# A change to a kernel

A Trainium2 kernel in raw Bass. Each change is traced through the code before it is run; then its result is given, and at the end why.

## The inputs

The reference program's inputs, by name, type and shape:

~~~text
x: float32 [6250, 256]
src: int32 [100000]
dst: int32 [100000]
edge_weight: float32 [100000]
L0_gnn_W_weight: float32 [256, 256]
L0_gnn_W_bias: float32 [256]
L0_ffn_W_ih: float32 [1024, 256]
L0_ffn_W_hh: float32 [1024, 256]
L0_ffn_b_ih: float32 [1024]
L0_ffn_b_hh: float32 [1024]
L0_ffn_W_lin: float32 [2, 256]
L0_ffn_b_lin: float32 [2]
L0_ffn_fw_att: float32 [1, 256]
L0_ffn_bw_att: float32 [1, 256]
~~~

## The kernel

This version passes the check below. Parts that the changes do not touch are left out, as marked.

~~~python
from contextlib import ExitStack
import concourse.bass as bass
from concourse import mybir
N, D, E = 6250, 256, 100000
P = 128
G4 = 4 * D
H = D // 2
EP = 125
EC = E // EP
EMPTY = 64 * P
SEGS, SEGL = 125, 50
NB = SEGL
CC = 16
CHUNKS = EC // CC
PORTIONS = (18, 32)
BB = NB
# ... lines 17 to 27 left out
TILES = (EP * CC * COLD + NB * (P - 1)) // P
FULL = -(-(EP * CC * PORTIONS[0] - NB * (P - 1)) // P)
TIL = (FULL, TILES - FULL)
TFROM = (0, FULL)
RUN = 510
TMAX = max(TIL)
RECS = tuple(-(-t // P) for t in TIL)
RROWS = 32 * P
HOTAT = TILES
LISTED = max(TILES, -(-(2 * EC + BB * CC) // 3))
RING = 16
HALF = 8
PACE = 10
WIDE = 2 * PACE
AHEAD = 4
HOTS = 8
HELD = 5
PSR = 4
WARM = 64
FIFTIETH, FRACTION = 5243, 18
LEAD = WARM - SEGL
LAG, FIRST = 3, 1
LOOK, PARTIAL = 8, 4
LOOK_1 = 12
XW = SEGS + 2
XC = 8 * XW
TOL = 2.0 ** -19
LEAVING = (0, 4, 12, 24, 37, NB)
# ... lines 56 to 62 stand in the diff
ENDING = HALVES // 2 - 1
ROWS_IN_A = {3: 1, 7: 2, 11: 3, 15: 4}
ROWS_IN_B = {5: 5, 9: 6, 14: 7, 18: 8, 23: 9}
INDEX_AT = 400
STEPS_A_PLACE = PACE + 1
LOADED = 12
TAB = FULL + 28 * PACE
ADDS = NB * STEPS_A_PLACE + RUN - NB * PACE
EPS = 1e-5
CLOSED = -1.0e4
def build(nc, A, out, slow_sweeps=SEGS, tol=TOL):
    f32, i32, u8 = mybir.dt.float32, mybir.dt.int32, mybir.dt.uint8
    u32 = mybir.dt.uint32
    bf16 = mybir.dt.bfloat16
    ALU = mybir.AluOpType
    ACT = mybir.ActivationFunctionType
    AX = mybir.AxisListType
    ds = bass.ds
    RMAX = bass.bass_isa.ReduceOp.max
    sup_d = nc.dram_tensor("support_scratch", [N, D], f32).ap()
    rec_d = nc.dram_tensor("record_scratch", [RROWS, 2 * BLK], f32).ap()
    rec_tiles = rec_d.rearrange("(t b) k -> t (b k)", b=P // BLK)
    xp_d = nc.dram_tensor("gate_input_scratch", [SEGL // 2, P, 2 * XC], f32).ap()
    with ExitStack() as ctx:
        def sb(name, shape, dt=f32):
            return ctx.enter_context(nc.sbuf_tensor(name, shape, dt))
        def pb(name, shape, dt=f32):
            return ctx.enter_context(nc.psum_tensor(name, shape, dt))
# ... lines 91 to 96 left out
        ident, iota, before, shift, ones = (consts[:, i, :] for i in range(5))
# ... lines 98 to 107 left out
        w_ih = sb("w_ih", [P, 2, G4])
# ... lines 109 to 118 left out
        late = listed[:].rearrange("p k t -> p (k t)")
# ... lines 120 to 146 left out
        pr = sb("pr", [P, 2, G4])
        gmax = sb("gmax", [P, 1])
        gall = sb("gall", [P, 1])
        flag = sb("flag", [1, 1], i32)
        gate = sb("gate", [SEGS, 2])
        flat_a = big_a[:].rearrange("p b f -> p (b f)")
        flat_c = big_c[:].rearrange("p b f -> p (b f)")
        flat_pr = pr[:].rearrange("p q f -> p (q f)")
        flat_w = w_ih[:].rearrange("p k f -> p (k f)")
        def at(home, first, rows, *dims, dt=f32):
            size = 1
            for n in dims:
                size *= n
            words = -(-size // 2) if dt == bf16 else size
            view = home[0:rows, first:first + words]
            if dt != f32:
                view = view.bitcast(dt)[:, 0:size]
            names = "abcde"[:len(dims)]
            spaced = " ".join(names)
            return view.rearrange(f"p ({spaced}) -> p {spaced}", **dict(zip(names, dims))) if len(dims) > 1 else view
        src_sb = at(flat_pr, 0, EP, EC, dt=i32)
        dst_sb = at(flat_pr, EC, EP, EC, dt=i32)
        bk = at(flat_pr, 2 * EC, EP, EC, dt=bf16)
        w_sb = at(late, 0, EP, EC)
        cum = at(late, EC, CHUNKS, BB * CC)
        posf = at(late, EC + BB * CC, EP, EC)
        bk_i = at(late, EC + BB * CC, EP, EC, dt=i32)
# ... lines 174 to 180 stand in the diff
        high_b = at(late, EC, CHUNKS, BB * CC, dt=bf16)
        tile_iota = tile_row[0:NB + 1, :]
        place_iota = at(xn[:].rearrange("p q f -> p (q f)"), 0, P, NB, CC, dt=bf16)
        oneh = at(flat_c, 0, P, HOTS, P)
        w_hh = at(flat_c, 1024, P, 2, G4)
        quad = at(flat_c, 4096, EP, CHUNKS, 4, CC)
        slot_h = at(flat_c, 7296, EP, 2, CC, P)
        tile_ge = at(flat_c, 2816, NB + 1, TILES)
        no_out = at(flat_c, 3584, SEGS, 2, D)
        slot_x = [at(flat_a, i * CC * P, EP, CC, P) for i in range(2)]
        HOMES = ((0, 30), (30, 43), (43, CHUNKS))
        ROWS = EP + 2
        masks = [at(home, first_word, ROWS, b - a, BB, CC, dt=bf16)
                 for (a, b), home, first_word in zip(HOMES, (flat_a, flat_c, flat_c), (0, 7296, 0))]
        def mask(k, n, rows=EP):
            home = [k < b for a, b in HOMES].index(True)
            first = HOMES[home][0]
            return masks[home][0:rows, k - first:k - first + n, :, :]
        ring = at(flat_a, 0, P, WIDE, D)
        col_v = at(flat_a, 4096, EP, 2, CC, 2, BLK)
        col_h = at(flat_a, 9728, EP, CC, BLK)
        rect = at(flat_a, 11136, P, -(-TMAX // P), 2 * P)
        rect_hot = at(flat_a, 12416, HOTT, 2 * P)
        hot_seg_1 = at(flat_c, 10240, P, 2, HOTP, P)
        hot_dst_1 = at(flat_c, 10752, P, 2, HOTP, HOTROWS)
        hot_sum = at(flat_c, 11072, HOTROWS, P)
        hot_sup = at(flat_c, 11200, HOTROWS, D)
        hot_w, hot_seg, hot_dst = (at(flat_c, 11456 + i * HOTT, P, HOTT) for i in range(3))
        hot_i, hot_l = (at(flat_c, 11456 + (3 + i) * HOTT, P, HOTT, dt=i32) for i in range(2))
        raw_s, raw_d = (at(flat_a, 4096 + i * EC, EP, EC, dt=i32) for i in range(2))
        raw_w, raw_f = (at(flat_a, 4096 + (2 + i) * EC, EP, EC) for i in range(2))
        redo_row = at(flat_a, 0, EP, D)
        redo_1 = at(flat_a, 256, EP, 2, P)
        seg_first = at(flat_a, 512, EP, SEGS)
        redo_key = at(flat_a, 640, EP, NB)
        redo_at = at(flat_a, 700, EP, 1, dt=u32)
        spread = at(flat_c, 1024, CHUNKS, SPREADS, SIDE, 2 * BB)
        pos_i, slot_i, line_i = (at(flat_a, 7296 + i * EC, EP, EC, dt=i32) for i in range(3))
        from_b, row_b = (at(flat_c, 3072 + i * SIDE * BB, P, SIDE, BB) for i in range(2))
        pack_i, low_i = (at(flat_a, 7296 + i * TMAX, P, TMAX, dt=i32) for i in range(2))
        act_if = at(flat_c, 4096, P, 2, 2, SEGS)
        prods = at(flat_c, 4600, P, 2, 2, SEGS)
        act_g = at(flat_c, 5100, P, 2, SEGS)
        c_s = at(flat_c, 5350, P, 2, 2, SEGS)
        act_o = at(flat_c, 5850, P, 2, SEGS)
        act_c = at(flat_c, 6100, P, 2, SEGS)
        h_s = at(flat_c, 6350, P, 2, 2, SEGS)
        start = at(flat_c, 6850, P, 2, 2, SEGS)
        gap = at(flat_c, 7350, P, 2, 2, SEGS - 1)
        back = [at(flat_c, 7850 + 130 * x, P, P + 1) for x in range(2)]
        run, diff, base, t_s, t_o, w_even, w_odd = (late[0:SEGS, i * D:(i + 1) * D] for i in range(7))
        runs_of = (run, late[0:SEGS, 7 * D:8 * D])
        total = base
        weighed = (w_even, w_odd)
        own = big_a[0:SEGS, :, :]
# ... lines 236 to 242 stand in the diff
        load_s = sem("load_sources")
        load_e = sem("load_edges")
        load_x = [sem(f"load_x{i}") for i in range(3)]
        zeroed = sem("zeroed")
        rec_zero = sem("records_zeroed")
        iota_r = sem("place_iota_ready")
        v = sem("vector_chain")
        masked = sem("bucket_masks_ready")
        counted = sem("chunk_counts_summed")
        cnt_r = sem("chunk_counts_ready")
        runs = sem("chunk_runs_summed")
        base_r = sem("chunk_bases_ready")
        digits = sem("base_digits_in_masks")
        ends_t = sem("ends_transposed")
        ge_done = sem("tile_compare_done")
        table_s = sem("tile_blocks_summed")
        table_t = sem("tile_blocks_taken")
        rank_p = sem("ranks_in_psum")
        rank_t = sem("ranks_taken")
        spread_r = sem("chunk_blocks_spread")
        wide_p = sem("chunk_blocks_in_psum")
        wide_t = sem("chunk_blocks_taken")
        where_r = sem("block_rows_ready")
        col_r = sem("column_onehots_ready")
        built = sem("chunk_onehots_ready")
        slots_r = sem("slot_distances_and_onehots_by_scalar")
# ... lines 269 to 344 left out
        redo_g = sem("redo_column_gathered")
        redo_d = sem("redo_keys_ready")
        redo_o = sem("redo_onehot_ready")
        redo_p = sem("redo_product_done")
        redo_a = sem("redo_product_added")
        segt = sem("segment_totals_ready")
        segp = sem("segment_prefix_done")
        res = sem("result_ready")
        out_s = sem("result_stored")
        block = ctx.enter_context(nc.Block())
        STEPS = WARM + SEGL
        STORES = (len(LEAVING) - 1) * 32
        def gates_home(q, x):
            return bank[2 - 2 * q + x]
        def cell_home(q):
            return bank[5 + q]
        def homes(x, q, far):
            if far:
                return (bank[4][:, x * 2 * SEGS:(x + 1) * 2 * SEGS].rearrange("p (c k) -> p c k", c=2),
                        gates_home(q, x)[:, 0:SEGS])
            return act_if[:, x, :, :], act_o[:, x, :]
        SUPPORT_STORES = [32 * ((-(-NB // STORED) + 1 - q) // 2) for q in range(2)]
        def wide_home(i):
            return bank[2 + i % 2] if i < SIDE else bank[0]
        def raw(t):
            return pr[0:SEGS, t // STORED % 2, t % STORED * D:(t % STORED + 1) * D]
        def scattered(k):
            return k * 16
        K0 = PORTIONS[0]
        HALVES_B = -(-TIL[0] // HALF)
        def chunk_at(t):
            return t // SPACING if t % SPACING == 0 and t // SPACING < PORTIONS[1] else None
        def by_scalar(k):
            return k < K0 and k % 3 == 2
        def redo_home(i):
            return bank[4 + 3 * i][0:SEGS, 0:D]
        def first_tile(it, q):
            return it * WIDE + (q - FIRST) * PACE
        def tiles_at(it, q):
            return max(0, min(PACE, RUN - first_tile(it, q))) if isinstance(it, int) else PACE
        POSITION = (0, 2, 3, 4, 5, 6, 7, 9, 10, 11)
        ADDS_BEFORE = (-3, -1, 0, 1, None, 2, 3, 5, 6, 7)
        def place_row(g, it, q, shift):
            if isinstance(g, int):
                return g + (SEGL - LEAD) if g < LEAD else g - LEAD
            return g + shift
        def slots_home(k):
            return slot_x[k // 3 % 2] if by_scalar(k) else slot_h[:, k % 2]
        PARTS = ((0, 112), (112, SEGS))
        EARLY = FORE + RANKING + MID
        @block.sync
        def _(sp):
            HOTC = HOT * CC
            HOTE = EP * HOTC
            def load_edges_of(tile, name, loaded):
                for a, b in PARTS:
                    sp.dma_start(tile[a:b, 0:EC - HOTC],
                                 A[name][HOTE:E].rearrange("(p c) -> p c", p=EP)[a:b, :]).then_inc(loaded, 16)
                sp.dma_start(tile[:, EC - HOTC:EC], A[name][0:HOTE].rearrange("(p c) -> p c", p=EP)).then_inc(loaded, 16)
            load_edges_of(src_sb, "src", load_s)
            sp.dma_start(consts[:], A["consts"].rearrange("k p f -> p k f")).then_inc(load_c, 16)
            load_edges_of(w_sb, "edge_weight", load_e)
# ... lines 407 to 448 left out
            with sp.Fori(0, LEAD // 2) as it:
                store_pair(it, it + (SEGL - LEAD) // 2)
            with sp.Fori(LEAD // 2, SEGL // 2 - 1) as it:
# ... lines 452 to 464 left out
            with sp.Fori(SEGL // 2 + 1, WARM // 2) as it:
                for q in range(2):
                    load_gate_input(it * 2 + q, it - LEAD // 2, q)
            with sp.Fori(WARM // 2, STEPS // 2) as it:
# ... lines 469 to 479 left out
            with sp.If(ok == 0):
# ... lines 481 to 485 left out
                with sp.Fori(0, SEGL // 2) as it:
                    store_pair(it + SEGL // 2, it)
                sp.wait_ge(st2, 16 * SEGL)
                with sp.Fori(0, slow_sweeps) as sweep:
                    with sp.Fori(0, SEGL // 2) as it:
# ... lines 491 to 497 left out
        def _(pool):
# ... lines 499 to 514 left out
            for k in range(K0):
                pool.wait_ge(where_r, k // SIDE + 1)
                add_blocks(k, where_b[:, k:k + 1])
                if EARLY + k < NB:
                    finish_support(EARLY + k)
            def gather(t):
                hh, j = t // HALF, t % HALF
                if j == 0:
                    pool.wait_ge(gst, hh + 1)
                pool.wait_ge(prod, t + RING - LOOK_1)
                pool.indirect_dma_start(
                    out=ring[:, t % RING, :], out_offset=None, in_=sup_d,
                    in_offset=bass.IndirectOffsetOnAxis(ap=stg_g[:, hh % 2, j:j + 1], axis=0)).then_inc(gat[t % RING], 16)
            def load_records(p):
                pool.wait_ge(table_t, 1)
                pool.wait_ge(scat, scattered(sum(PORTIONS[:p + 1])))
                if p > 0:
                    pool.wait_ge(turned, 2)
                pool.sem_inc(go, 1)
                for j in range(RECS[p]):
                    n, c = min(P, TIL[p] - j * P), p * RECS[0] + j
                    pool.indirect_dma_start(
                        out=rect[0:n, j, :], out_offset=None, in_=rec_tiles,
                        in_offset=bass.IndirectOffsetOnAxis(ap=rec_row[0:n, c:c + 1], axis=0)
                    ).then_inc(rec_h if j == 0 else rec_l, 16)
            load_records(0)
            for q in range(2):
                pool.wait_ge(st0[q], SUPPORT_STORES[q])
            def second_portion(k):
                pool.wait_ge(gi_r, k - K0 + 1)
                add_blocks(k, stg_i[:, k % 2:k % 2 + 1])
            for t in range(TIL[0]):
                gather(t)
                i = chunk_at(t + 1)
                if i is not None and i >= 3:
                    second_portion(K0 + i - 3)
            for i in range((TIL[0]) // SPACING - 2 if TIL[0] // SPACING < PORTIONS[1] else PORTIONS[1] - 3, PORTIONS[1]):
                second_portion(K0 + i)
            load_records(1)
            def gather_place(it, q):
                r = (q - FIRST) % 2
                pool.wait_ge(gst, it * 2 + (HALVES_B + q + 1 - FIRST))
                pool.sem_inc(go, 1)
                for n in range(tiles_at(it, q)):
                    s = (1 - r) * PACE + n
                    if n % PARTIAL == 0:
                        pool.wait_ge(prod, it * WIDE + (RING + TFROM[1] + (q - FIRST) * PACE + n - LOOK))
                        pool.sem_inc(go, 1)
                    pool.indirect_dma_start(
                        out=ring[:, s, :], out_offset=None, in_=sup_d,
                        in_offset=bass.IndirectOffsetOnAxis(ap=stg_g[:, r, n:n + 1], axis=0)).then_inc(gat[s], 16)
            gather_place(0, 1)
            with pool.Fori(1, ENDING) as it:
                for q in range(2):
                    gather_place(it, q)
            for q in range(2):
                if tiles_at(ENDING, q) > 0:
                    gather_place(ENDING, q)
            def output(j, n, q):
                w = weighed[q]
                pool.wait_ge(terms_r, n + 1)
                if not isinstance(n, int) or n > 0:
                    pool.wait_ge(o_v, n)
                G.tensor_tensor(runs_of[1 - q], runs_of[q], w, ALU.add).then_inc(run_s, 1)
                G.tensor_tensor(t_o, w, bw[0:SEGS, :], ALU.mult)
                G.tensor_tensor(t_s, runs_of[q], diff, ALU.mult).then_inc(step_t, 1)
                pool.wait_ge(step_t, n + 1)
# ... lines 582 to 588 left out
            with pool.Fori(1, SEGL // 2) as it:
# ... lines 590 to 595 left out
            with pool.If(ok == 0):
                with pool.Fori(0, EC) as c:
# ... lines 598 to 602 left out
                with pool.Fori(0, slow_sweeps) as sweep:
                    with pool.Fori(0, SEGL // 2) as it:
# ... lines 605 to 607 left out
        def _(act):
# ... lines 609 to 663 left out
            for k in range(2, K0, 3):
# ... lines 665 to 667 left out
            def stage_gather(tile0, q, count=HALF):
                nc.scalar.copy(stg_g[:, q, 0:count], row_of[:, ds(tile0, count)]).then_inc(gst, 1)
            def stage_rows(k):
                act.wait_ge(scat, scattered(k - 1))
                nc.scalar.copy(stg_i[:, k % 2:k % 2 + 1], where_b[:, k:k + 1]).then_inc(gi_r, 1)
            def stage_values(k):
                act.wait_ge(built, k - 1)
                nc.scalar.copy(bank[2 + k % 2][0:EP, 0:4 * CC], quad[:, k, :, :].rearrange("p v c -> p (v c)")
                               ).then_inc(val_p, 1)
            def copy_records(k):
                act.wait_ge(permed, k + 3)
                act.wait_ge(scat, scattered(k - 1))
                nc.scalar.copy(stg_r[:, k % 2, :].rearrange("p (r v) -> p v r", v=2),
                               bank[1][:, 0:2 * BLK].rearrange("p (v r) -> p v r", v=2)).then_inc(evac, 1)
            def stage_half(hh):
                if hh >= 2:
                    act.wait_ge(prod, RING + (hh - 1) * HALF)
                stage_gather(hh * HALF, hh % 2, min(HALF, TIL[0] - hh * HALF))
            act.wait_ge(unpacked, 1)
            stage_half(0)
            stage_half(1)
            act.wait_ge(unpacked, 2)
            for i in range(2):
                stage_values(K0 + i)
            act.wait_ge(where_r, SIDE)
            for t in range(1, TIL[0]):
                if t % HALF == 0 and t // HALF >= 2:
                    stage_half(t // HALF)
                i = chunk_at(t)
                if i is not None:
                    if i + 1 < PORTIONS[1] and i >= 1:
                        stage_values(K0 + i + 1)
                    if i >= 2:
                        copy_records(K0 + i - 2)
                        stage_rows(K0 + i - 2)
            for i in range(PORTIONS[1] - 2, PORTIONS[1]):
                copy_records(K0 + i)
                stage_rows(K0 + i)
            def take_input(j, q, x, free=None):
                act.wait_ge(pj2[x], j + 1)
                if free is not None:
                    act.wait_ge(seeded[x], free)
                    act.wait_ge(st2, j * 8 - q * 8)
                for c in range(4):
                    ins = nc.scalar.activation(gate_in[q][:, 4 * x + c, 2:XW], bank[2 + x][:, c * SEGS:(c + 1) * SEGS],
                                               ACT.Identity, bias=bias[:, 4 * x + c:4 * x + c + 1])
                ins.then_inc(xe_r[x], 1)
            def copy_input(j, q, first=False):
                copy_transposed(j, q, xt_p2, pj2[1], xt_r2, first, 2)
            def seed_half(q, x, w, b, home):
                nc.scalar.copy(bank[b + x][:, 0:4 * SEGS].rearrange("p (c k) -> p c k", c=4),
                               home[q][:, 4 * x:4 * x + 4, w:w + SEGS]).then_inc(seeded[x], 1)
            def seed_cells(u, pair, q, w):
                act.wait_ge(xp_l[q], pair * 16 - (SEGL // 2 * 16 - 16))
                for x in range(2):
                    act.wait_ge(a_o[x], u - 1)
                given = taken_in[q].rearrange("p (x c) k -> p x c k", x=2)
                nc.scalar.copy(cell_home(q)[:, 0:2 * SEGS].rearrange("p (x k) -> p x k", x=2),
                               given[:, :, 0, w:w + SEGS]).then_inc(seeded_g, 1)
            def seed_gates(u, pair, q, w, x, extra=0):
                act.wait_ge(xp_l[q], pair * 16 - (SEGL // 2 * 16 - 16))
                act.wait_ge(h_r[x], u + extra)
                given = taken_in[q].rearrange("p (x c) k -> p x c k", x=2)
                nc.scalar.copy(gates_home(q, x)[:, SEGS:4 * SEGS].rearrange("p (c k) -> p c k", c=3),
                               given[:, x, 1:4, w:w + SEGS]).then_inc(seeded[x], 1)
# ... lines 733 to 779 left out
            def place(it, q, w=0):
                h = 2 * it + q if isinstance(it, int) else HALVES + 1
                following = tiles_at(it + q, 1 - q) if isinstance(it, int) else PACE
                j, u = it * 2 + (q - LAG), it * 2 + (q - LAG - 1)
                if h > LAG + 1:
                    tanh_c(u - 1, 1 - q, 1)
                g = it * 2 + (q - FIRST)
                if h > FIRST and following > 0:
                    act.wait_ge(prod, it * WIDE + (RING + TFROM[1] + (q - FIRST) * PACE))
                    stage_gather(it * WIDE + (TFROM[1] + (q + 1 - FIRST) * PACE), (q + 1 - FIRST) % 2, following)
                if not isinstance(g, int) or g < NB:
                    act.wait_ge(sum_p, g + 1)
                    nc.scalar.copy(hot_sum[:, 0:SEGS], bank[5][0:HOTROWS, 0:SEGS]).then_inc(sum_r, 1)
                if h > LAG:
                    take_and_seed(u, q, w)
                    gates(u, q, 0)
                    if h == HALVES - 1:
                        copy_input(j, 1 - q)
                    gates(u, q, 1)
                if h >= LAG and h != HALVES - 1:
                    copy_input(j, 1 - q, h < LAG + 2)
                if h > LAG:
                    tanh_c(u, q, 0)
# ... lines 803 to 809 left out
            for h in range(FIRST, 2 * LAG):
                place(h // 2, h % 2)
            with act.Fori(LAG, (LEAD + LAG + 1) // 2) as it:
                for q in range(2):
                    place(it, q)
            with act.Fori((LEAD + LAG + 1) // 2, ENDING) as it:
                for q in range(2):
                    place(it, q, 1)
            for h in range(2 * ENDING, HALVES):
                place(h // 2, h % 2, 1)
# ... lines 820 to 831 left out
            with act.Fori(SEGL // 2, (WARM - 2) // 2) as it:
# ... lines 833 to 836 left out
            with act.Fori(WARM // 2, STEPS // 2 - 1) as it:
# ... lines 838 to 843 left out
            with act.If(ok == 0):
                with act.Fori(0, SEGL // 2) as it:
# ... lines 846 to 851 left out
                with act.Fori(0, slow_sweeps) as sweep:
# ... lines 853 to 856 left out
                    with act.Fori(0, SEGL // 2 - 1) as it:
# ... lines 858 to 863 left out
        def _(dve):
            count = [0]
            def link(ins):
                count[0] += 1
                ins.then_inc(v, 1)
                dve.wait_ge(v, count[0])
# ... lines 870 to 893 left out
            link(V.tensor_reduce(sums[:, 0:1], before, AX.X, ALU.add))
            link(V.tensor_scalar(block_no[:, 0:1], sums[:, 0:1], -1.0, float(P - 1), ALU.mult, ALU.add))
            split = float(K0)
# ... lines 897 to 918 left out
            hb = BB * CC // 2
            link(V.tensor_tensor_scan(cum[:, 0:hb], bank[0][0:CHUNKS, 0:hb], w_sb[0:CHUNKS, 0:hb], 0.0,
                                      ALU.add, ALU.bypass))
            link(V.tensor_tensor_scan(cum[:, hb:], bank[1][0:CHUNKS, 0:hb], w_sb[0:CHUNKS, 0:hb],
                                      cum[:, hb - 1:hb], ALU.add, ALU.bypass))
# ... lines 924 to 928 left out
            V.tensor_tensor(cum[:, 0:hb], cum[:, 0:hb], bank[0][0:CHUNKS, 0:hb], ALU.subtract)
            link(V.tensor_tensor(cum[:, hb:], cum[:, hb:], bank[1][0:CHUNKS, 0:hb], ALU.subtract))
# ... lines 931 to 991 left out
            link(V.tensor_scalar(until_1[:, 0:NB], runs_f, float(TIL[0]), None, ALU.min))
# ... lines 993 to 997 left out
            V.tensor_tensor(step_1[:, 0:NB], tiles_f, cnt, ALU.subtract).then_inc(ends_r, 1)
            link(V.tensor_tensor(hot_n, run_c[:, 1:BB + 1], run_c[:, 0:BB], ALU.subtract))
            link(V.tensor_tensor(hot_n, hot_n, bank[2][0:CHUNKS, 0:BB], ALU.add))
            link(V.tensor_scalar(hot_n, hot_n, hot_p, None, ALU.mult))
            link(V.tensor_reduce(over, hot_n, AX.X, ALU.max))
            link(V.tensor_scalar(blocks_n, blocks_n, float(P), None, ALU.is_gt))
            link(V.scalar_tensor_tensor(over, over, float(HOTP * P), blocks_n, ALU.is_gt, ALU.max))
            dve.wait_ge(ends_t, 1)
            link(V.tensor_copy(ends_col[:], bank[3][0:NB + 1, 0:8].rearrange("p (i e) -> p i e", e=2)[:, :, 0]))
            for p in range(2):
                ins = V.tensor_scalar(tile_ge[:, TFROM[p]:TFROM[p] + TIL[p]], tile_iota[:, 0:TIL[p]],
                                      ends_col[:, p:p + 1], None, ALU.is_ge)
            ins.then_inc(ge_done, 1)
            moments_of_x(1)
            spread_of_x(PIECES[1], BY_VECTOR)
            dve.wait_ge(table_s, 1)
            V.tensor_scalar(table[0:1, 0:FULL], bank[2][0:1, 0:FULL], float(SEGL - LEAD), float(D), ALU.add, ALU.mult)
            groups = (TAB - FULL) // PACE
            V.tensor_scalar(by_place[:, 0:groups, 0:PACE], bank[2][0:1, FULL:TAB].rearrange("o (g n) -> o g n", n=PACE),
                            float(SEGL - LEAD), float(D), ALU.add, ALU.mult)
            V.tensor_scalar(by_place[:, groups:, 0:PACE],
                            bank[3][0:1, 0:FULL + RUN - TAB].rearrange("o (g n) -> o g n", n=PACE),
                            float(SEGL - LEAD), float(D), ALU.add, ALU.mult)
            for p in range(2):
                for j in range(RECS[p]):
                    n, c = min(P, TIL[p] - j * P), p * RECS[0] + j
# ... lines 1024 to 1045 stand in the diff
                V.tensor_copy(quad[:, first:end, 2, :], columns(slot_i[:, a:b]))
                link(V.tensor_copy(quad[:, first:end, 3, :], columns(line_i[:, a:b])))
            firsts = ident[0:CHUNKS, 0:CHUNKS].rearrange("p (m o) -> p m o", o=1)
            def spread_blocks(i):
                m = i * SIDE
                if i >= SPREADS:
                    dve.wait_ge(wide_p, i - SPREADS + 1)
                V.tensor_tensor(
                    spread[:, i % SPREADS, :, :], several(block_c[:].rearrange("p x b -> p (x b)"), SIDE),
                    firsts[:, m:m + SIDE, :].broadcast_to([CHUNKS, SIDE, 2 * BB]), ALU.mult).then_inc(spread_r, 1)
            spread_blocks(0)
            numbers_of(0, PORTIONS[0])
            spread_blocks(1)
            def rows_of_blocks(i):
                dve.wait_ge(wide_p, i + 1)
                if i > 0:
                    dve.wait_ge(where_r, i)
                got = wide_home(i)[:, 0:SIDE * 2 * BB].rearrange("p (k x b) -> p k x b", k=SIDE, x=2)
                shape = [P, SIDE, BB]
                link(V.tensor_scalar(from_b, got[:, :, 0, :], block_no[:, 0:1], None, ALU.is_le))
                V.tensor_tensor(row_b, from_b, got[:, :, 1, :], ALU.mult).then_inc(wide_t, 1)
                dve.wait_ge(wide_t, i + 1)
                link(V.tensor_reduce(from_b[:, :, 0], row_b, AX.X, ALU.max))
                V.tensor_scalar(where_b[:, i * SIDE:(i + 1) * SIDE], from_b[:, :, 0], block_no[:, 0:1], None, ALU.add
                                ).then_inc(where_r, 1)
            def build(k):
                dve.wait_ge(permed, k + 1)
                if k < K0:
                    given = quad[:, k, :, :]
                else:
                    dve.wait_ge(val_p, k - (K0 - 1))
# ... lines 1077 to 1089 left out
            def copy_records(k):
                dve.wait_ge(permed, k + 3)
                if k >= 2:
                    dve.wait_ge(scat, scattered(k - 1))
                V.tensor_copy(stg_r[:, k % 2, :].rearrange("p (r v) -> p v r", v=2),
                              bank[k % 2][:, 0:2 * BLK].rearrange("p (v r) -> p v r", v=2)).then_inc(evac, 1)
# ... lines 1096 to 1107 left out
            def unpack_all(p):
                unpack(p, 0, P, 2 * p + 1, 1)
                unpack(p, P, TIL[p], 2 * p + 2, 0)
# ... lines 1111 to 1119 left out
            for k in range(K0):
                if k + 2 < K0:
# ... lines 1122 to 1124 left out
                copy_records(k)
            numbers_of(PORTIONS[0], CHUNKS)
# ... lines 1127 to 1148 left out
            link(V.tensor_scalar(limit[:], block_no[:, 0:1], float(PACE), float((LAG - FIRST) * PACE), ALU.mult, ALU.add))
# ... lines 1150 to 1153 left out
            link(V.tensor_reduce(hot_max[0:EP, 0:HOT], quad[:, COLD:CHUNKS, 0, :], AX.X, ALU.max))
            link(V.tensor_reduce(hot_max[0:EP, HOT:HOT + 1], hot_max[0:EP, 0:HOT], AX.X, ALU.max))
# ... lines 1156 to 1165 left out
            for t in range(TIL[0]):
                i = chunk_at(t)
                if i is not None:
                    build(K0 + i)
# ... lines 1170 to 1174 left out
                if t + AHEAD < TIL[0]:
# ... lines 1176 to 1181 left out
            def moments_of(j, q, row):
                dve.wait_ge(added, PSR + TFROM[1] + ADDS if isinstance(j, int) and (j + LAG - FIRST) * STEPS_A_PLACE > ADDS
                            else j * STEPS_A_PLACE + (PSR + TFROM[1] + (LAG - FIRST) * STEPS_A_PLACE))
# ... lines 1185 to 1260 left out
            def place(it, q, shift=0):
                h = 2 * it + q if isinstance(it, int) else HALVES
                first, count = first_tile(it, q), tiles_at(it, q)
                j, u, p = it * 2 + (q - LAG), it * 2 + (q - LAG - 1), 1 - q
                row = (row_of_place(j) if j >= 0 else 0) if isinstance(it, int) else j + shift
                scaling, stepping, leaving = h >= LAG, h > LAG, h > LAG + 1
# ... lines 1267 to 1391 left out
            for h in range(FIRST, 2 * LAG):
                place(h // 2, h % 2)
            turning = (LEAD + FIRST) // 2
            turned_to = (LEAD + LAG) // 2
            with dve.Fori(LAG, turning) as it:
                for q in range(2):
                    place(it, q, SEGL - LEAD)
            for it in range(turning, turned_to + 1):
                for q in range(2):
                    place(it, q)
            with dve.Fori(turned_to + 1, ENDING) as it:
                for q in range(2):
                    place(it, q, -LEAD)
            for h in range(2 * ENDING, HALVES):
                place(h // 2, h % 2)
# ... lines 1407 to 1445 left out
            with dve.Fori(SEGL // 2, WARM // 2) as it:
# ... lines 1447 to 1454 left out
            with dve.Fori(1, SEGL // 2) as it:
# ... lines 1456 to 1461 left out
            def gap_of_states():
                V.tensor_tensor(gap[:, 0, :, :], h_s[:, 0, :, 0:SEGS - 1], start[:, 0, :, 1:SEGS], ALU.subtract)
                link(V.tensor_tensor(gap[:, 1, :, :], c_s[:, 0, :, 0:SEGS - 1], start[:, 1, :, 1:SEGS], ALU.subtract))
                link(V.tensor_reduce(gmax[:], gap.rearrange("p s x k -> p (s x k)"), AX.X, ALU.max,
# ... lines 1466 to 1487 left out
            with dve.If(ok == 0):
# ... lines 1489 to 1494 left out
                with dve.Fori(0, EC) as c:
# ... lines 1496 to 1499 left out
                    with dve.Fori(0, NB // 2) as m:
# ... lines 1501 to 1509 left out
                dve.wait_ge(redo_a, EC * NB + 2)
                with dve.Fori(0, SEGL // 2) as it:
# ... lines 1512 to 1526 left out
                with dve.Fori(0, slow_sweeps) as sweep:
# ... lines 1528 to 1544 left out
                    with dve.Fori(1, SEGL // 2) as it:
# ... lines 1546 to 1555 left out
        def _(pe):
            mm = nc.tensor.matmul
            hb = BB * CC // 2
            for k in range(CHUNKS):
# ... lines 1560 to 1567 left out
                for y in range(2):
                    ins = mm(bank[y][0:CHUNKS, 0:hb], band[0:EP, CHUNKS - 1 - k:2 * CHUNKS - 1 - k],
                             m[:, y * hb:(y + 1) * hb], start=k == 0, stop=k == CHUNKS - 1)
# ... lines 1571 to 1592 left out
            cnt = tab[:, 0, :]
            for t in range(2):
                turn_rows(t)
            pe.wait_ge(cnt_r, 1)
            mm(bank[2][0:CHUNKS, 0:BB], earlier, cnt, start=True, stop=True)
            mm(bank[2][0:CHUNKS, P // 2:P // 2 + BB], first, cnt, start=True, stop=True)
            mm(bank[2][0:CHUNKS, P:P + BB], cold, cnt, start=True, stop=True).then_inc(runs, 1)
            for t in range(SOON):
                support(t)
            pe.wait_ge(ends_r, 1)
            for i in range(4):
                ins = mm(bank[3][0:NB + 1, 2 * i:2 * i + 2], quota[:, i, :], leader, start=True, stop=True)
            ins.then_inc(ends_t, 1)
            for t in range(SOON, FORE - 2):
                support(t)
            pe.wait_ge(ge_done, 1)
            mm(bank[2][0:1, 0:TAB], turn[:], tile_ge[0:NB, 0:TAB], start=True, stop=True)
            mm(bank[3][0:1, 0:TILES - TAB], turn[:], tile_ge[0:NB, TAB:TILES], start=True, stop=True)
            for p in range(2):
                for j in range(RECS[p]):
                    n, c, t = min(P, TIL[p] - j * P), p * RECS[0] + j, TFROM[p] + j * P
                    ins = mm(bank[3][0:n, INDEX_AT + 2 * c:INDEX_AT + 2 * c + 2], tile_ge[:, t:t + n], ends_col[:, 2:4],
                             start=True, stop=True)
            ins.then_inc(table_s, 1)
            for t in range(FORE - 2, FORE):
                support(t)
            def ranks(k):
# ... lines 1620 to 1626 stand in the diff
                pe.wait_ge(spread_r, i + 1)
                if 2 <= i < SIDE:
                    pe.wait_ge(wide_t, i - 1)
                if i >= SIDE:
                    pe.wait_ge(unpacked, 2)
                    pe.wait_ge(wide_t, i)
                mm(wide_home(i)[:, 0:SIDE * 2 * BB], ones[0:CHUNKS, :],
                   spread[:, i % SPREADS, :, :].rearrange("p k b -> p (k b)"), start=True, stop=True
                   ).then_inc(wide_p, 1)
            pe.wait_ge(table_t, 1)
            pe.wait_ge(digits, 16 * 2 * len(HOMES))
            for k in range(CHUNKS):
                ranks(k)
                if k % (CHUNKS // RANKING) == 1:
                    support(FORE + k // (CHUNKS // RANKING))
            for t in range(FORE + RANKING, EARLY):
                support(t)
            blocks_of(0)
            def permute(k, free, b):
                pe.wait_ge(built, k + 1)
                if by_scalar(k):
                    pe.wait_ge(slots_r, k // 3 * 2 + 2)
                pe.wait_ge(evac, free)
                for c in range(CC):
                    once = col_v[:, k % 2, c, :, :].rearrange("p (o v) n -> p o (v n)", o=1)
                    ins = mm(bank[b][:, 0:4 * BLK].rearrange("p (o n) -> p o n", o=2), slots_home(k)[:, c, :],
                             once.broadcast_to([EP, 2, 2 * BLK]), start=c == 0, stop=c == CC - 1)
                ins.then_inc(permed, 1)
            def turn_records(p, blocks):
                for x in range(2):
                    for j in blocks:
                        n = min(P, TIL[p] - j * P)
# ... lines 1659 to 1666 left out
            def turn_all_records(p):
                pe.wait_ge(rec_h, 16 * (p + 1))
                pe.wait_ge(evac, sum(PORTIONS[:p + 1]) + 2)
# ... lines 1670 to 1673 left out
                turn_records(p, range(1, -(-TIL[p] // P)))
            pe.sem_inc(prod, RING)
            for k in range(K0):
# ... lines 1677 to 1693 left out
            for t in range(TIL[0]):
                tile(t, t, t // RING + 1)
                i = chunk_at(t + 1)
                if i is not None and i >= 1:
                    permute(K0 + i - 1, K0 + i + 1, 1)
                    if i in ROWS_IN_B:
                        blocks_of(ROWS_IN_B[i])
                elif t + 1 == SPACING * PORTIONS[1]:
# ... lines 1702 to 1757 left out
            def recur(u, q, extra=0, back_of=None):
# ... lines 1759 to 1779 left out
                if back_of is not None:
# ... lines 1781 to 1787 left out
            def place(it, q):
                h = 2 * it + q if isinstance(it, int) else HALVES + 1
                first, j, u, p = first_tile(it, q), it * 2 + (q - LAG), it * 2 + (q - LAG - 1), 1 - q
                turning, stepping = h >= LAG, h > LAG
# ... lines 1792 to 1819 left out
                        ins = product(q, 1, 0, c, 0)
                    ins.then_inc(g_r[0], 1)
                hot_product(g)
                if h == HALVES - 1:
                    turn_input(j, p)
                if stepping:
                    pe.wait_ge(seeded[1], u + 1)
                    for c in range(4):
                        product(q, 0, 1, c, 0)
                tile_of(7)
                if stepping:
                    for c in range(4):
                        ins = product(q, 1, 1, c, 0)
                    ins.then_inc(g_r[1], 1)
                tile_of(8)
                tile_of(9)
                if turning and h != HALVES - 1:
                    turn_input(j, p, h == LAG)
            turn_all_records(1)
            pe.wait_ge(unpacked, 4)
            pe.wait_ge(hot_u, 1)
            pe.wait_ge(load_hot, 16)
            pe.wait_ge(load_w, 16 * 8)
            any_bits = rank_b[:, 0:SEGS].rearrange("p (o c) -> p o c", o=1).broadcast_to([P, 4, SEGS])
            for b in range(2):
                ins = mm(bank[b][:, 0:4 * SEGS], rank_b[:], any_bits, start=True, stop=True)
            ins.then_inc(bits, 1)
# ... lines 1847 to 1856 stand in the diff
                ins = mm(bank[b][:, 0:4 * SEGS], rank_b[:], any_bits, start=True, stop=True)
            ins.then_inc(bits, 1)
            for x in range(2):
                project_input(SEGL - 1, 1, x, range(4))
            for x in range(2):
                pe.wait_ge(xe_r[x], SEGL)
                mm(bank[2 + x][:, 0:4 * SEGS], rank_b[:], any_bits, start=True, stop=True).then_inc(bits, 1)
                pe.wait_ge(seeded[x], SEGL)
                for k in range(2):
                    pe.wait_ge(h_r[k], SEGL)
                    for c in range(4):
                        ins = product(1, k, x, c, 0)
                ins.then_inc(g_r[x], 1)
            with pe.Fori(SEGL // 2, WARM // 2) as it:
                for q in range(2):
                    recur(it * 2 + q, q)
            pe.wait_ge(anew, 1)
            recur(WARM, 0)
            recur(WARM + 1, 1, 0, 0)
            with pe.Fori(1, SEGL // 2) as it:
                recur(it * 2 + WARM, 0, 0, it * 2 - 1)
                recur(it * 2 + (WARM + 1), 1, 0, it * 2)
            for x in range(2):
                pe.wait_ge(h_r[x], STEPS + 1)
            turn_back(SEGL - 1, 0)
            def prefix(nth):
                pe.wait_ge(segt, nth + 1)
# ... lines 1884 to 1888 left out
            with pe.If(ok == 0):
                pe.sem_inc(redo_p, 2)
                with pe.Fori(0, EC) as c:
                    pe.wait_ge(redo_g, c * 16 + 16)
                    pe.sem_inc(pgo, 1)
                    with pe.Fori(0, NB // 2) as m:
# ... lines 1895 to 1899 left out
                with pe.Fori(0, SEGL // 2) as it:
# ... lines 1901 to 1909 left out
                with pe.Fori(0, slow_sweeps) as sweep:
# ... lines 1911 to 1914 left out
                    with pe.Fori(1, SEGL // 2) as it:
# ... lines 1916 to 1922 left out
def kernel(**inputs):
# ... lines 1924 to 1929 left out
    def edges(name, empty):
        laid = np.full(EP * EC, empty, a[name].dtype)
# ... lines 1932 to 1957 left out
~~~

## The check

Each version is built for the chip and then run in the instruction-level simulator with its race detector on. The run must end, and the outputs must be finite and agree with the reference within bounds. A version can fail by a data race, a semaphore race, a deadlock, NaN or inf, wrong values, a read of memory that it has not written, or a refusal by the build. The simulator fills memory that was never written with NaN and refuses most reads of bytes that still belong to an earlier tile. The race detector takes semaphore waits and drains, with what follows from them, as order. Queue order serves between TensorE's matmuls and transposes, except in the row-tile case below; on another engine it does not order a compute instruction's write after an earlier compute instruction's read, whatever the distance. It also counts as data races, when nothing orders them, two engines on one PSUM bank and 32-partition quadrant, reads included; two matmuls from different row tiles of one tiling mode into one bank and quadrant; and two Pool instructions in which different Q7 cores both read or both write the same 16 partitions, the cores being counted from each operand's start partition. A wait on an engine's compute instruction covers its earlier compute instructions. Most reads of SBUF or PSUM bytes last written under another tensor's name are refused, padding included.

## Change 1, to the kernel above

~~~diff
--- before.py
+++ after.py
@@ -56,7 +56,7 @@
 PIECES = (0, 17, 34, NB)
 STORED = 4
 SOON, FORE, RANKING, MID = 7, 14, 25, 3
-SPACING = 7
+SPACING = 6
 BY_VECTOR, AT_ONCE, RSTD_AT = 34, 10, 3
 GUESS = 0x5F3759DF
 HALVES = SEGL + LAG
@@ -174,7 +174,6 @@
         slot_of = bk_i
         nothing = flat_w
         part_i = at(flat_w, 0, EP, EC, dt=i32)
-        part_f = at(flat_w, G4, EP, EC)
         base_i = at(flat_w, 0, CHUNKS, BB * CC, dt=i32)
         part_b = at(flat_w, G4, CHUNKS, BB * CC, dt=i32)
         low_b = at(xn[:].rearrange("p q f -> p (q f)"), 0, CHUNKS, BB * CC, dt=bf16)
@@ -236,7 +235,8 @@
         x1 = big_b[0:SEGS, :, :]
         taken_in = [at(flat_c, 8192 + 1024 * q, P, 8, XW) for q in range(2)]
         gate_in = [at(flat_pr, q * XC, P, 8, XW) for q in range(2)]
-        bank = [pb(f"bank{i}", [P, 512]) for i in range(8)]
+        banks = pb("banks", [P, 8, 512])
+        bank = [banks[:, i, :] for i in range(8)]
         load_w = sem("load_weights")
         load_g = sem("load_gnn_weights")
         load_c = sem("load_constants")
@@ -1024,22 +1024,19 @@
                     ins = V.tensor_scalar(rec_row[0:n, c:c + 1], bank[3][0:n, INDEX_AT + 2 * c + p:INDEX_AT + 2 * c + p + 1],
                                           block_no[0:n, 0:1], float(j * P), ALU.add, ALU.add)
             ins.then_inc(table_t, 1)
-            posf2 = [posf, part_f]
-            def take_ranks(k, y):
-                dve.wait_ge(rank_p, 2 * k + y + 1)
-                V.tensor_reduce(posf2[y][:, k * CC:(k + 1) * CC],
-                                bank[2 * (k % 2) + y][0:EP, 0:hb].rearrange("p (b c) -> p c b", c=CC), AX.X, ALU.max
-                                ).then_inc(rank_t, 1)
+            def take_ranks(k):
+                dve.wait_ge(rank_p, 2 * k + 2)
+                V.tensor_reduce(posf[:, k * CC:(k + 1) * CC],
+                                banks[0:EP, 2 * (k % 2):2 * (k % 2) + 2, 0:hb].rearrange("p y (b c) -> p c y b", c=CC),
+                                AX.XY, ALU.max).then_inc(rank_t, 1)
             for k in range(CHUNKS):
-                for y in range(2):
-                    take_ranks(k, y)
+                take_ranks(k)
                 if k == RSTD_AT:
                     dve.wait_ge(spread_x, 2 * (NB - BY_VECTOR))
                     scales_of_x(PIECES[1], NB)
-            dve.wait_ge(rank_t, 2 * CHUNKS)
+            dve.wait_ge(rank_t, CHUNKS)
             def numbers_of(first, end):
                 a, b = first * CC, end * CC
-                link(V.tensor_tensor(posf[:, a:b], posf[:, a:b], part_f[:, a:b], ALU.max))
                 link(V.tensor_scalar(pos_i[:, a:b], posf[:, a:b], -float(RANKED), None, ALU.add))
                 V.tensor_scalar(slot_i[:, a:b], pos_i[:, a:b], 5, None, ALU.arith_shift_right)
                 link(V.tensor_scalar(line_i[:, a:b], pos_i[:, a:b], BLK - 1, None, ALU.bitwise_and))
@@ -1620,7 +1617,7 @@
                 m = mask(k, 1, ROWS).rearrange("p k b c -> p (k b c)")
                 for y in range(2):
                     if k >= 2:
-                        pe.wait_ge(rank_t, 2 * k + y - 3)
+                        pe.wait_ge(rank_t, k - 1)
                     mm(bank[2 * (k % 2) + y][0:EP, 0:hb], rank_b[0:ROWS, 0:EP], m[:, y * hb:(y + 1) * hb],
                        start=True, stop=True).then_inc(rank_p, 1)
             def blocks_of(i):
@@ -1847,10 +1844,7 @@
             pe.wait_ge(added, PSR + TFROM[1])
             for h in range(FIRST, 2 * LAG):
                 place(h // 2, h % 2)
-            with pe.Fori(LAG, ENDING) as it:
-                for q in range(2):
-                    place(it, q)
-            for h in range(2 * ENDING, HALVES):
+            for h in range(2 * LAG, HALVES):
                 place(h // 2, h % 2)
             pe.wait_ge(added, PSR + TFROM[1] + ADDS)
             for b in (5, 6):
~~~

### Trace

1. Hunks in order.
   - `SPACING` goes from 7 to 6. It is used in `chunk_at`, in Pool's tail range and in PE's `elif t + 1 == SPACING * PORTIONS[1]`. It touches built, val_p, permed, evac, scat, gi_r, prod and gst.
   - `part_f`, a view in `w_ih`, is dropped.
   - Eight PSUM tensors become one `banks` [P, 8, 512] with slices as `bank[i]`.
   - `take_ranks` makes one XY reduce per chunk over two banks, and `rank_t` counts once per chunk. The final wait is `CHUNKS`, and the max with `part_f` goes.
   - PE's `ranks` waits on `rank_t` for k - 1.
   - PE's `Fori(LAG, ENDING)` is unrolled in Python.

2. Numbers for the first portion. EC = 800, CHUNKS = 50, K0 = 18. FULL = ceil((125·16·18 - 50·127)/128) = ceil(29650/128) = 232, so TIL[0] = 232. `chunk_at(t)` gives i = t/6 for t = 0, 6, ..., 186 (i = 31). At t = 192 it gives None, since 32 is not below 32. Before the change the last was t = 217 and the `elif` matched at t + 1 = 224. Now it matches at t + 1 = 192, after tile 191, with 40 tiles still to come instead of 8.

3. Does Pool still do every chunk once? In the loop i = 3..31 gives chunks K0..K0+28. The tail has 232//6 = 38, not below 32, so it starts at 29 and gives K0+29..K0+31. All 32 are covered.

4. Counting bases. `build(k)` waits `permed, k + 1` and `copy_records(k)` waits `permed, k + 3`, so permed carries two increments from before and `permute(k)` raises it to k + 3. `turn_all_records` waits `evac, sum(...) + 2`, so evac also begins with two, and `copy_records(k)` raises it to k + 3.

5. Middle trip, i = 10. PE after tile 59 runs `permute(K0 + 9, K0 + 11, 1)`, which needs `copy_records(K0+8)`. ScalarE does that at t = 60. Before it, ScalarE has passed `stage_half(7)` at t = 56, needing prod 16 + 48, tiles 0..47, all done. The copy needs `permute(K0+8)`, issued after tile 53, and scat for chunks through K0+6, which Pool issues after gather 53. Gather 53 needs prod 57, tiles through 40. VectorE's `build(K0+9)` at t = 54 needs `permute(K0+7)` and `stage_values(K0+9)` from t = 48. The middle flows.

6. Last regular trip, i = 31. PE after tile 185 runs `permute(K0+30, K0+32, 1)`, needing `copy_records(K0+29)`, which ScalarE does at t = 186. `stage_half(23)` at t = 184 needs tiles through 175. It passes.

7. The final permute. After tile 191 PE takes the `elif`. Its body begins at the omitted line 1702. The chunk left is K0+31. The printed ScalarE `copy_records` reads `bank[1]` for every k, the last included, so this permute has to write bank 1. Before its matmuls `permute` has `pe.wait_ge(evac, free)`. By the printed pattern free is K0 + 32 + 1 = 51, reached by `copy_records(K0+30)`; a smaller value would let PE overwrite bank 1 before chunk K0+30 is copied out. The exact argument is unseen.

8. When does ScalarE do `copy_records(K0+30)`? Inside its t loop the copies are for K0+i-2 with i at most 31, hence through K0+29. The last two come in `for i in range(PORTIONS[1] - 2, PORTIONS[1])`, after t has run to 231. On the way stand `stage_half(24)` at t = 192 up to `stage_half(28)` at t = 224, each waiting `prod, RING + (hh - 1) * HALF`.
   - hh = 24 needs 16 + 184, tiles through 183: done.
   - hh = 25 needs 16 + 192, tiles through 191: done.
   - hh = 26, at t = 208, needs 16 + 200, tiles through 199.
   
   PE has issued tiles through 191 only and stands at the final permute, so prod stays at 208 against the 216 wanted.

9. Can anything else release either side? evac in this stretch is raised only by ScalarE's copies; VectorE's `copy_records` runs over `range(K0)`. prod rises by PE's tiles. PE's queue lets only LDWEIGHTS move ahead, and a later tile cannot pass the waiting permute. So PE waits for evac 51, with 50 present after K0+29, and ScalarE waits for prod 216. Under the old spacing the permute came after tile 223, and the last half, hh = 28, needed 16 + 216, tiles through 215. ScalarE passed it and reached the tail copies. That contrast shows where the cycle opens.

10. The wide reduce. `banks[0:EP, 2*(k%2):..., 0:hb]` with hb = 50·16/2 = 400 gives [125, 2, 400], rearranged to p c y b with strides 1, 512, 16 inside one partition. XY reduces y and b, leaving 16 columns. Its one tensor input is fp32 PSUM, which VectorE may read over several banks; the output is SBUF. It waits `rank_p, 2 * k + 2`, both matmuls. PE for k = 2 waits rank_t 1, the take of k = 0; for k = 49 it waits 48, the take of k = 47, which used the same banks. Bank reuse is closed by `pe.wait_ge(rank_t, k - 1)`.

11. `posf` now holds the whole maximum. `dve.wait_ge(rank_t, CHUNKS)` wants 50 from 50 increments, before `numbers_of`. The deleted max was the only printed reader of `part_f`.

12. One PSUM tensor of 8·512 fp32 is 16 KiB per partition, exactly all eight banks. Each slice is one 2 KiB bank, so matmuls still stay inside a bank.

13. Unrolled PE places. HALVES = 53, ENDING = 25; the old loop covered h = 6..49 and the remainder h = 50..52. `range(6, 53)` covers the same. `tiles_at` for it ≤ 24 is min(10, 510 - first), with first at most 480, so 10 as before. Inner lines 1792 to 1819 are left out. This code is reached only after the first portion.

14. Weighing. The rank hunks come earlier and hold. The first fault met is the cycle at tile 191: PE's last permute on evac against ScalarE's `stage_half(26)` on prod. It depends on no timing. The residual doubt is the unseen body of the `elif`; if it waited less, the alternative would be a race on bank 1. The forecast is a hang.

Verdict before the run: it deadlocks (chance of passing: 4 in 100).

### Result

The version deadlocked.

~~~text
DeadlockException: Deadlock detected!
simulate(): machine quiescent with 43 timeline(s) still parked — deadlock:
  core 0 I-130: parked on SemWait { wait: SyncWait { sync_type: semaphore, id: 134, ant_name: Some("blocks_added"), wait_mode: sem_ge_imm, wait_value: Some(800), wait_reg: None }, receive_overhead_ns: 0 }
  core 0 I-13946: parked on SemWait { wait: SyncWait { sync_type: semaphore, id: 133, ant_name: Some("chunk_records_copied"), wait_mode: sem_ge_imm, wait_value: Some(51), wait_reg: None }, receive_overhead_ns: 29 }
  core 0 I-1588: parked on SemWait { wait: SyncWait { sync_type: semaphore, id: 169, ant_name: Some("tile_product_done"), wait_mode: sem_ge_imm, wait_value: Some(209), wait_reg: None }, receive_overhead_ns: 8 }
[cut]
~~~

## Trying a fix

Steps 7 to 9 found this cycle. `chunk_records_copied` at 51 is PE's final permute wanting `evac` 18 + 33, which only `copy_records(K0 + 30)` raises. `tile_product_done` at 209 matches Pool's `gather(205)`, 205 + 4, held at 208 by the stopped tiles. ScalarE must copy chunk K0 + 30 before `stage_half(26)`.

~~~diff
--- before.py
+++ after.py
@@ -701,5 +701,8 @@
                         copy_records(K0 + i - 2)
                         stage_rows(K0 + i - 2)
-            for i in range(PORTIONS[1] - 2, PORTIONS[1]):
+                elif t == SPACING * PORTIONS[1]:
+                    copy_records(K0 + PORTIONS[1] - 2)
+                    stage_rows(K0 + PORTIONS[1] - 2)
+            for i in range(PORTIONS[1] - 1, PORTIONS[1]):
                 copy_records(K0 + i)
                 stage_rows(K0 + i)
~~~

At t = 192 the copy of K0 + 30 needs its permute, issued after tile 185, and `scat` through K0 + 28, which Pool issues after gather 185. It raises `evac` to 51 and frees PE. K0 + 31 stays in the tail, since its `scat` wait needs Pool's own tail. `evac` and `gi_r` keep their totals and order. The main doubt is later code that the hang hid: the unrolled PE places, and the left-out rest of the `elif`. Chance of passing: 82 in 100.

The patched version passed the check.

The pass confirms the cycle and runs past tile 191, through the left-out rest of the `elif` and the unrolled PE places; the patched version was not run on a chip. The patch cures the fault. It gives up no hunk, though chunk K0 + 31 stays in ScalarE's tail.

## Why change 1 failed

No increment can meet either wait: each engine's next increment stands behind its own wait in queue order. The rule comes from the code and the message. The Trainium skill's "Debugging Trainium Hangs" names unsatisfiable waits as a cause of hangs, so a chip would hang too (not run). In the passing kernel, spacing 7 put the permutation after tile 223, and ScalarE's last half needed tiles only through 215.

The trace in hindsight. Steps 7 to 9 decided it, and they hold: evac 50 against 51, prod 208 against 216. Step 7 inferred the argument of the final permutation from the printed pattern with the `elif` body left out, and the message's 51 confirms it. Step 4 likewise inferred the two starting increments of evac. ScalarE's own parked wait is not in the printed part of the message. Step 8 did not follow Pool, whose tail issues the scatter of K0 + 29 after gather 231; the patched version therefore leaves the copy of K0 + 31 in ScalarE's tail. The reduce, the single PSUM tensor and the unrolled places are kept in the patched version. Step 13 left lines 1792 to 1819 open; the failing run did not get that far, and the patched version passed with them.

To carry over. When the spacing of one work stream interleaved into another shrinks, find for each engine where the last items fall: an item left in a tail loop on one engine but awaited mid-loop by another can close a cycle. Recount the waits at the last regular trip and at the trips after it.
